# A change to a kernel

A Trainium2 kernel in raw Bass. Each change is traced through the code before it is run; then its result is given, and at the end why.

## The inputs

From the reference program:

~~~python
kernel_name = 'mk_seq_postln_d1_jaxref_r8_ac1e08'
~~~

The reference program's inputs, by name, type and shape:

~~~text
L0_attn_x: float32 [16, 256, 128]
L0_attn_in_w: float32 [128, 256]
L0_attn_in_b: float32 [256]
L0_attn_conv_w: float32 [256, 1, 4]
L0_attn_conv_b: float32 [256]
L0_attn_A_log: float32 [16]
L0_attn_B_mat: float32 [16, 256]
L0_attn_C_mat: float32 [16, 256]
L0_attn_D_vec: float32 [256]
L0_attn_gate_w: float32 [128, 256]
L0_attn_gate_b: float32 [256]
L0_attn_dt1_w: float32 [256, 16]
L0_attn_dt1_b: float32 [16]
L0_attn_dt2_w: float32 [16, 256]
L0_attn_dt2_b: float32 [256]
L0_attn_out_w: float32 [256, 128]
L0_attn_out_b: float32 [128]
L0_ffn_wqkv: float32 [2, 128, 1536]
L0_ffn_q_scale: float32 [2, 64]
L0_ffn_k_scale: float32 [2, 64]
L0_ffn_wo: float32 [2, 512, 128]
L0_ffn_ln_g: float32 [2, 128]
L0_ffn_ln_b: float32 [2, 128]
L0_ffn_w1: float32 [2, 128, 682]
L0_ffn_b1: float32 [2, 682]
L0_ffn_w2: float32 [2, 341, 128]
L0_ffn_b2: float32 [2, 128]
~~~

## The kernel

This version passes the check below. Parts that the changes do not touch are left out, as marked.

~~~python
from contextlib import ExitStack
import concourse.bass as bass
from concourse import mybir
F32 = mybir.dt.float32
BF16 = mybir.dt.bfloat16
ALU = mybir.AluOpType
ACT = mybir.ActivationFunctionType
AX = mybir.AxisListType
P = 128
D = 128
DI = 256
HALF = DI // P
NST = 16
RANK = 16
TAPS = 4
BATCH, SEQ = 16, 256
SEQS = 2
GROUPS = BATCH // SEQS
TOK = SEQS * SEQ
TILES = TOK // P
SEQP = SEQ + 1
LAYERS, HEADS, DH, WIN = 2, 8, 64, 64
INNER = HEADS * DH
PAIRS = HEADS // 2
HID = int(D * 4 * 2 / 3)
CH = [(0, 128), (128, 128), (256, HID - 256)]
NCH = len(CH)
QK_SCALE = 8.0
EPS = 1e-5
A_RING = 3
R_RING = 3
UNITS = LAYERS * TILES
PRELUDE = ("enter", "activate", "rank", "step_size", "skip")
MASKED = -3.0e38
TINY_A = 1e-6
PV = {}
PV_COLS = 0
for _name, _n in (("in_b", HALF), ("gate_b", HALF), ("conv_b", HALF), ("conv_w", HALF * TAPS),
                  ("D", HALF), ("dt1_b", 1), ("dt2_b", HALF), ("B", HALF * NST), ("C", HALF * NST),
                  ("ln_g", LAYERS), ("ln_b", LAYERS), ("b1a", LAYERS * NCH), ("b1g", LAYERS * NCH)):
    PV[_name] = PV_COLS
    PV_COLS += _n
BV = {}
BV_COLS = 0
for _name, _n in (("A_log", NST), ("out_b", D), ("qk_scale", LAYERS * 2 * DH), ("b2", LAYERS * D)):
    BV[_name] = BV_COLS
    BV_COLS += _n
def order(layers):
    states = iter(range(NST))
    for l in layers:
        yield "ffn", "layer_in", (l,)
    for s in range(UNITS + 3):
        yield "ffn", "slot", (s,)
        if s < len(PRELUDE):
            yield "mamba", PRELUDE[s], ()
        else:
            yield "mamba", "state", (next(states),)
        if s == UNITS + 1 and 0 in layers:
            yield "ffn", "norm", (0,)
            yield "mamba", "state", (next(states),)
    if 1 in layers:
        yield "ffn", "norm", (1,)
    for _ in range(4):
        yield "mamba", "state", (next(states),)
    for l in layers:
        yield "ffn", "ffn", (l,)
    for n in states:
        yield "mamba", "state", (n,)
    if 1 in layers:
        yield "ffn", "final", ()
    yield "mamba", "leave", ()
def build(nc, t, out):
    with ExitStack() as ctx:
        def sb(name, shape, dt=F32):
            return ctx.enter_context(nc.sbuf_tensor(name, shape, dt))
        per_group = {}
        def signal(name, per=1):
            semaphore = ctx.enter_context(nc.semaphore(name))
            per_group[id(semaphore)] = per
            return semaphore
        def at(semaphore, g, n=None):
            per = per_group[id(semaphore)]
            return g * per + (per if n is None else n)
        in_w = sb("in_w", [P, DI])
        gate_w = sb("gate_w", [P, DI])
# ... lines 86 to 100 left out
        rope_s = sb("rope_s", [P, LAYERS, 2, 2, DH])
        diag = sb("diag", [P, HALF, NST + 1, P])
        negA = sb("negA", [P, NST])
        rA = sb("rA", [P, NST])
        halfA = sb("halfA", [P, NST])
        tiny = sb("tiny", [P, NST])
        keep = sb("keep", [P, NST])
        expand = sb("expand", [P, NST])
        any_tiny = sb("any_tiny", [P, 1])
        none_tiny = sb("none_tiny", [P, 1])
        flag = sb("flag", [P, 1], mybir.dt.int32)
        wsum = sb("wsum", [P, HALF, NST + 1])
        half_cw = sb("half_cw", [P, HALF * TAPS])
        half_cb = sb("half_cb", [P, HALF])
# ... lines 115 to 122 left out
        th = sb("th", [P, HALF * SEQS, SEQ])
        gate = sb("gate", [P, HALF * SEQS, SEQ])
        u = sb("u", [P, HALF * SEQS, SEQP])
        du = sb("du", [P, HALF * SEQS, SEQP])
        delta = sb("delta", [P, HALF * SEQS, SEQ])
        dt1_s = sb("dt1_s", [RANK, TOK])
        decay = sb("decay", [P, A_RING, HALF * SEQS, SEQP])
        scan = sb("scan", [P, R_RING, HALF * SEQS, SEQP])
        x1 = sb("x1", [P, TILES, D])
        m_st = sb("m_st", [P, TILES, 6])
# ... lines 133 to 164 left out
        Y = [ctx.enter_context(nc.psum_tensor(f"Y{i}", [P, TOK], F32)) for i in range(HALF)]
        M = ctx.enter_context(nc.psum_tensor("M", [P, TOK], F32))
        F = [ctx.enter_context(nc.psum_tensor(f"F{i}", [P, TOK], F32)) for i in range(5)]
        w_in = ctx.enter_context(nc.semaphore("weights_in"))
        out_done = ctx.enter_context(nc.semaphore("out_done"))
        xT_in = ctx.enter_context(nc.semaphore("xT_in"))
        xres_in = ctx.enter_context(nc.semaphore("xres_in"))
# ... lines 172 to 241 left out
        f_var = by_layer("f_var")
# ... lines 243 to 257 left out
        def col(name, i=0, rows=P):
            return pv[0:rows, PV[name] + i:PV[name] + i + 1]
        def seqs(ap):
            return ap.rearrange("p (s l) -> p s l", s=SEQS)
        W_IN = [0]
        def run(eng, mamba, ffn):
            def turn(gm, gs):
                for who, step, args in order([l for l in range(LAYERS) if gs[l] is not None]):
                    if who == "mamba" and gm is not None and step in mamba:
                        mamba[step](gm, *args)
                    if who == "ffn" and step in ffn:
                        ffn[step](gs, *args)
            turn(0, (None, None))
            turn(1, (0, None))
            turn(2, (1, 0))
            with eng.Fori(3, GROUPS) as g:
                turn(g, (g - 1, g - 2))
            turn(None, (GROUPS - 1, GROUPS - 2))
            turn(None, (None, GROUPS - 1))
        def unit(gs, n):
            if 0 <= n < UNITS and gs[n % LAYERS] is not None:
                return n % LAYERS, gs[n % LAYERS], n // LAYERS
            return None
# ... lines 281 to 284 left out
        def _(sp):
            loads = [(in_w[:, :], t["in_w"]), (gate_w[:, :], t["gate_w"]),
                     (dt1_w[:, :, :], t["dt1_w"].rearrange("(h p) r -> p h r", h=HALF)),
                     (dt2_w[:, :], t["dt2_w"]),
                     (pv[:, :], t["pv"]), (bv[:, :], t["bv"].partition_broadcast(P)),
                     (ident[:, :], t["ident"]),
                     (shift[:, :], t["shift"]), (carry[:, :], t["carry"]),
                     (prob[:, 0:2, :], t["mask"]),
                     (rope_c[:, 0], t["rope_c"]), (rope_s[:, 0], t["rope_s"]),
                     (rope_c[:, 1], t["rope_c"]), (rope_s[:, 1], t["rope_s"]),
                     (out_w[:, :, :], t["out_w"].rearrange("(h p) n -> p h n", h=HALF)),
                     (wqkv[:, :, :], t["wqkv"].rearrange("l p n -> p l n")),
                     (wo[:, :, :, :], t["wo"].rearrange("l (c p) n -> p l c n", p=P)),
                     (w1[:, :, :], t["w1"].rearrange("l p n -> p l n"))]
            for l in range(LAYERS):
                loads.append((w2[:, l, 0:2, :], t["w2"][l, 0:2 * P, :].rearrange("(c p) n -> p c n", p=P)))
                loads.append((w2[0:CH[2][1], l, 2, :], t["w2"][l, 2 * P:HID, :]))
            for dst, src in loads:
                sp.dma_start(dst, src).then_inc(w_in, 16)
            W_IN[0] = 16 * len(loads)
            def load_x(g):
                sp.dma_start(xT[:, :], t["xT"][g]).then_inc(xT_in, 16)
                sp.dma_start(xres[:, :, :], t["x"][g].rearrange("(t p) d -> p t d", p=P)).then_inc(xres_in, 16)
            def store(g):
                sp.dma_start(out[g].rearrange("(t p) d -> p t d", p=P), xf[:, 1]).then_inc(out_done, 16)
            load_x(0)
            for g in range(1, 3):
                sp.wait_ge(g_ps, at(g_ps, g, 0))
                sp.wait_ge(x1_sb, at(x1_sb, g, 0))
                load_x(g)
            with sp.Fori(3, GROUPS) as g:
                sp.wait_ge(g_ps, at(g_ps, g, 0))
                sp.wait_ge(x1_sb, at(x1_sb, g, 0))
                load_x(g)
                sp.wait_ge(out_sb, at(out_sb, g - 3))
                store(g - 3)
            for g in range(GROUPS - 3, GROUPS):
                sp.wait_ge(out_sb, at(out_sb, g))
                store(g)
            sp.wait_ge(out_done, 16 * GROUPS)
        @block.gpsimd
        def _(pool):
# ... lines 327 to 329 left out
            pool.wait_ge(w_in, W_IN[0])
            def bias(g):
                pool.wait_ge(xres_in, g * 16 + 16)
                pool.tensor_tensor(xres[:, :, :], xres[:, :, :],
                                       bv[:, BV["out_b"]:BV["out_b"] + D].unsqueeze(1).to_broadcast((P, TILES, D)),
                                       ALU.add).then_inc(xb_sb, 1)
            def rstd(dst, ve, done):
                pool.tensor_tensor(dst[:, :], ve[:, :], expo[:, 0:TILES], ALU.pow).then_inc(done, 1)
            def mamba_norm(g):
                pool.wait_ge(m_var, at(m_var, g))
                rstd(m_rs, m_ve, m_rstd)
            def take(gs, l):
                g = gs[l]
                if l == 0:
                    pool.wait_ge(x1_sb, at(x1_sb, g))
                else:
                    pool.wait_ge(x3_sb[0], at(x3_sb[0], g))
                if not isinstance(g, int) or g > 0:
                    if l == 0:
                        pool.wait_ge(x3_sb[0], at(x3_sb[0], g, 0))
                    else:
                        pool.wait_ge(out_done, g * 16)
                none = zero[:, :].unsqueeze(1).to_broadcast((P, TILES, D))
                if l == 0 and gs[1] is not None:
                    pool.wait_ge(taken[1], at(taken[1], gs[1]))
                pool.tensor_tensor(xf[:, l], (x1, xmid)[l][:, :, :], none, ALU.add).then_inc(taken[l], 1)
                pool.tensor_tensor(x1c[:, l], x1[:, :, :] if l == 0 else x1c[:, 0], none, ALU.add).then_inc(taken[l], 1)
            def rope(gs, n):
                l, g, i = unit(gs, n)
                pool.wait_ge(ssc_sb[l], at(ssc_sb[l], g, i + 1))
                if before(gs, n):
                    lb, gb, ib = before(gs, n)
                    pool.wait_ge(qk_sb[lb], at(qk_sb[lb], gb, ib + 1))
                pool.tensor_tensor(rn[:, :], ssc[:, :], expo[:, 0:2 * HEADS], ALU.pow).then_inc(rn_sb[l], 1)
                pool.wait_ge(rope_mul[l], at(rope_mul[l], g, 2 * i + 2))
                pool.tensor_tensor(qk[:, n % 2], qc[:, :, :], qs[:, :, :], ALU.add).then_inc(rope_add[l], 1)
                pool.wait_ge(rope_add[l], at(rope_add[l], g, i + 1))
                pool.wait_ge(rn_sb[l], at(rn_sb[l], g, i + 1))
                flat = qk[:, n % 2].rearrange("p a (h x) -> p (a h) x", x=DH)
                pool.tensor_tensor(flat, flat, rn[:, :].unsqueeze(2).to_broadcast((P, 2 * HEADS, DH)),
                                   ALU.mult).then_inc(qk_sb[l], 1)
            def slot(gs, s):
                if unit(gs, s):
                    rope(gs, s)
                if s == 1:
                    for l in reversed(range(LAYERS)):
                        if gs[l] is not None:
                            take(gs, l)
            def norm(gs, l):
                g = gs[l]
                pool.wait_ge(f_var[l], at(f_var[l], g))
                rstd(f_rs, f_ve, f_rstd[l])
                pool.wait_ge(hn_sb[l], at(hn_sb[l], g))
                pool.tensor_tensor(xf[:, l], xf[:, l], bv[:, BV["b2"] + l * D:BV["b2"] + (l + 1) * D].unsqueeze(1)
                                   .to_broadcast((P, TILES, D)), ALU.add).then_inc(xb_steps[l], 1)
                pool.wait_ge(xb_steps[l], at(xb_steps[l], g, 1))
                other = x1c[:, 1] if l == 1 else zero[:, :].unsqueeze(1).to_broadcast((P, TILES, D))
                pool.tensor_tensor(xf[:, l], xf[:, l], other, ALU.add).then_inc(xb_steps[l], 1)
            def final(gs):
                pool.wait_ge(z_var, at(z_var, gs[1]))
                rstd(f_rs, f_ve, z_rstd)
            run(pool, {"enter": bias, "leave": mamba_norm}, {"slot": slot, "norm": norm, "final": final})
        @block.scalar
        def _(act):
            act.wait_ge(w_in, W_IN[0])
            act.activation(negA[:, :], bv[:, BV["A_log"]:BV["A_log"] + NST], ACT.Exp).then_inc(a_exp, 1)
            act.wait_ge(setup_done, 1)
            act.wait_ge(zeros_ready, 1)
            def mamba_in(g):
                for h in range(HALF):
                    act.wait_ge(u_ps, at(u_ps, g, h + 1))
                    act.activation(upre[:, h * SEQS:(h + 1) * SEQS, TAPS - 1:], seqs(Y[h][:, :]),
                                       ACT.Identity, bias=col("in_b", h)).then_inc(upre_sb, 1)
                for h in range(HALF):
                    act.wait_ge(g_ps, at(g_ps, g, h + 1))
                    act.activation(gate[:, h * SEQS:(h + 1) * SEQS, :], seqs((M, Y[0])[h][:, :]),
                                       ACT.Identity, bias=half_gb[:, h:h + 1], scale=0.5).then_inc(gh_sb, 1)
            def mamba_silu(g):
                act.wait_ge(gh_sb, at(gh_sb, g))
                act.wait_ge(conv, at(conv, g))
                act.activation(th[:, :, :], hu[:, :, :], ACT.Tanh).then_inc(th_u, 1)
                act.wait_ge(u_sb, at(u_sb, g))
                act.activation(th[:, :, :], gate[:, :, :], ACT.Tanh).then_inc(th_g, 1)
            def mamba_rank(g):
                act.wait_ge(d1_ps, at(d1_ps, g))
                act.activation(dt1_s[:, :], M[0:RANK, :], ACT.Identity, bias=col("dt1_b", 0, RANK)).then_inc(d1_sb, 1)
            def mamba_dt(g):
                act.wait_ge(gate_sb, at(gate_sb, g))
                for h in range(HALF):
                    act.wait_ge(z_ps, at(z_ps, g, h + 1))
                    act.activation(th[:, h * SEQS:(h + 1) * SEQS, :], seqs((Y[1], M)[h][:, :]),
                                       ACT.Abs, bias=col("dt2_b", h)).then_inc(za_sb, 1)
                act.wait_ge(za_sb, at(za_sb, g))
                act.activation(th[:, :, :], th[:, :, :], ACT.Exp, scale=-1.0).then_inc(e_sb, 1)
                act.wait_ge(e_sb, at(e_sb, g))
                act.activation(th[:, :, :], th[:, :, :], ACT.Ln, bias=1.0).then_inc(l_sb, 1)
            def mamba_decay(g, n):
                if n == 0:
                    act.wait_ge(delta_sb, at(delta_sb, g))
                if n >= A_RING:
                    act.wait_ge(scan_sb, at(scan_sb, g, n - A_RING + 1))
                act.activation(decay[:, n % A_RING, :, 1:], delta[:, :, :], ACT.Exp,
                                   scale=negA[:, n:n + 1]).then_inc(decay_sb, 1)
            def layer_in(gs, l):
                act.wait_ge(ht_ps[l], at(ht_ps[l], gs[l]))
                src = F[2 + l]
# ... lines 436 to 438 left out
            def squares(gs, n):
                l, g, i = unit(gs, n)
                if before(gs, n):
                    lb, gb, ib = before(gs, n)
                    act.wait_ge(ss_sb[lb], at(ss_sb[lb], gb, ib + 1))
                for a in range(2):
                    act.wait_ge(qk_ps[l], at(qk_ps[l], g, 2 * i + a + 1))
                    act.activation(sq[:, a, :], F[a][:, :], ACT.Square).then_inc(sq_sb[l], 1)
            def values(gs, n):
                l, g, i = unit(gs, n)
                act.wait_ge(v_ps[l], at(v_ps[l], g, i + 1))
                act.activation(v_odd[:, n % 3, :], F[2][:, :], ACT.Copy)
                if i % 2 == 0:
                    act.activation(v_even[WIN:P, l, 1 + i // 2, :], F[2][WIN:P, :], ACT.Copy)
                act.activation(v_even[0:WIN, l, (i % 2) * (1 + i // 2), :], F[2][0:WIN, :],
                               ACT.Copy).then_inc(v_sb[l], 1)
            def probs_T(gs, n):
                l, g, i = unit(gs, n)
                act.wait_ge(pT_ps[l], at(pT_ps[l], g, 2 * i + 2))
                act.activation(probT[:, 1::2, :], F[4][:, :].rearrange("p (h x) -> p h x", x=P),
                               ACT.Copy).then_inc(pTo_sb[l], 1)
            def qk_T(gs, n):
                l, g, i = unit(gs, n)
                j = i % 2
                act.wait_ge(qkT_ps[l], at(qkT_ps[l], g, 2 * i + 1))
                act.activation(qT[:, n % 2], F[3][:, :].rearrange("p (c x) -> p c x", x=P), ACT.Copy)\
                   .then_inc(qkT_sb[l], 1)
                act.wait_ge(qkT_ps[l], at(qkT_ps[l], g, 2 * i + 2))
                act.activation(kT[:, l, :, WIN + j * P:WIN + (j + 1) * P],
                               F[4][:, :].rearrange("p (c x) -> p c x", x=P), ACT.Copy).then_inc(qkT_sb[l], 1)
            def softmax(gs, n):
                l, g, i = unit(gs, n)
                for a in range(2):
                    act.wait_ge(nmax_sb[l], at(nmax_sb[l], g, 2 * i + a + 1))
                    for c in range(PAIRS):
                        h = 2 * c + a
                        ins = act.activation(prob[:, h, :], F[3 + a][:, c * P:(c + 1) * P], ACT.Exp,
                                             bias=nmax[:, n % 2, h:h + 1], accum_out=den[:, n % 2, h:h + 1])
                    ins.then_inc(prob_sb[l], 1)
            def out_T(gs, n):
                l, g, i = unit(gs, n)
                act.wait_ge(oT_ps[l], at(oT_ps[l], g, i + 1))
                act.activation(oT[:, :, :], F[2][:, :].rearrange("p (c x) -> p c x", x=P), ACT.Copy)\
                   .then_inc(oT_sb[l], 1)
            def slot(gs, s):
                if unit(gs, s):
                    squares(gs, s)
                if unit(gs, s - 2):
                    probs_T(gs, s - 2)
                if unit(gs, s):
                    values(gs, s)
                if unit(gs, s - 1):
                    qk_T(gs, s - 1)
                    softmax(gs, s - 1)
                if unit(gs, s - 2):
                    out_T(gs, s - 2)
            def norm(gs, l):
                act.wait_ge(hnT_ps[l], at(hnT_ps[l], gs[l]))
                act.activation(hnT[:, l, :], F[1][:, :], ACT.Identity, bias=col("ln_b", l),
                               scale=col("ln_g", l)).then_inc(hnT_sb[l], 1)
            def gelus(gs, l):
                g = gs[l]
                if l == 1 and gs[0] is not None:
                    act.wait_ge(w2_ps[0], at(w2_ps[0], gs[0]))
                for c, (_, n) in enumerate(CH):
                    act.wait_ge(up_ps[l], at(up_ps[l], g, 2 * c + 1))
                    act.activation(hid[0:n, c, :], F[(3, 0, 2)[c]][0:n, :], ACT.Gelu,
                                   bias=col("b1g", l * NCH + c, n)).then_inc(gelu_sb[l], 1)
            run(act, {"enter": mamba_in, "activate": mamba_silu, "rank": mamba_rank, "step_size": mamba_dt,
                      "state": mamba_decay},
                {"layer_in": layer_in, "slot": slot, "norm": norm, "ffn": gelus})
        @block.vector
        def _(dve):
            def once(ins, count=[0]):
                count[0] += 1
                ins.then_inc(setup, 1)
                dve.wait_ge(setup, count[0])
            dve.memset(zero[:, :], 0.0)
            dve.memset(u[:, :, 0:1], 0.0)
            dve.memset(du[:, :, 0:1], 0.0)
            dve.memset(decay[:, :, :, 0:1], 0.0)
            dve.memset(upre[:, :, 0:TAPS - 1], 0.0)
            dve.memset(hT[:, :, :, 0:1], 0.0)
# ... lines 522 to 537 left out
            once(dve.tensor_scalar(rA[:, :], rA[:, :], none_tiny[:, :], any_tiny[:, :], ALU.mult, ALU.add))
            w = wsum[:, :, 0:NST]
            once(dve.tensor_tensor(w, pv[:, PV["B"]:PV["B"] + HALF * NST].rearrange("p (h n) -> p h n", h=HALF),
                                   pv[:, PV["C"]:PV["C"] + HALF * NST].rearrange("p (h n) -> p h n", h=HALF), ALU.mult))
            once(dve.tensor_tensor(w, w, rA[:, :].unsqueeze(1).to_broadcast((P, HALF, NST)), ALU.mult))
            once(dve.tensor_reduce(wsum[:, :, NST], w, AX.X, ALU.add))
            once(dve.tensor_scalar(wsum[:, :, NST], wsum[:, :, NST], none_tiny[:, :], None, ALU.mult))
            once(dve.tensor_tensor(wsum[:, :, NST], pv[:, PV["D"]:PV["D"] + HALF], wsum[:, :, NST], ALU.subtract))
            for h in range(HALF):
                for n in range(NST + 1):
                    ins = dve.tensor_scalar(diag[:, h, n, :], ident[:, :], wsum[:, h, n:n + 1], None, ALU.mult)
            once(ins)
# ... lines 550 to 565 left out
            has_tiny = dve.value_load(flag[0:1, 0:1], min_val=0, max_val=1)
            def convolve(g):
                for h in range(HALF):
                    ab = slice(h * SEQS, (h + 1) * SEQS)
# ... lines 570 to 573 left out
                    for c in range(1, TAPS):
                        dve.wait_ge(conv, at(conv, g, k + c))
                        dve.scalar_tensor_tensor(out=hu[:, ab, :], in0=upre[:, ab, c:c + SEQ],
                                                     scalar=half_cw[:, k + c:k + c + 1], in1=hu[:, ab, :],
                                                     op0=ALU.mult, op1=ALU.add).then_inc(conv, 1)
            def activate(g):
                dve.wait_ge(th_u, at(th_u, g))
                dve.scalar_tensor_tensor(out=u[:, :, 1:], in0=th[:, :, :], scalar=1.0, in1=hu[:, :, :],
# ... lines 582 to 586 left out
                dve.tensor_tensor(du[:, :, 1:], u[:, :, 1:], u[:, :, 0:SEQ], ALU.subtract).then_inc(du_sb, 1)
            def step_size(g):
                for h in range(HALF):
                    dve.wait_ge(za_sb, at(za_sb, g, h + 1))
# ... lines 591 to 594 left out
                dve.tensor_tensor(delta[:, :, :], hu[:, :, :], th[:, :, :], ALU.add).then_inc(delta_sb, 1)
            def scan_state(g, n):
                def inputs_ready():
                    if n == 0:
# ... lines 599 to 608 left out
                with dve.Else():
# ... lines 610 to 620 left out
                    dve.tensor_tensor_scan(state, a.rearrange("p a l -> p (a l)"),
                                               du[:, :, :].rearrange("p a l -> p (a l)"), 0.0, ALU.mult, ALU.add).then_inc(scan_sb, 1)
            def gated(g):
                for h in range(HALF):
                    dve.wait_ge(y_ps, at(y_ps, g, h + 1))
                    ab = slice(h * SEQS, (h + 1) * SEQS)
                    dve.tensor_tensor(gate[:, ab, :], seqs(Y[h][:, :]), gate[:, ab, :], ALU.mult).then_inc(yg_sb, 1)
            def normalise(dst, src, mv, rs, sig):
                for i in range(TILES):
                    ins = dve.tensor_scalar(dst[:, i, :], src[:, i, :], mv[:, i, 0:1], rs[:, i:i + 1],
                                            ALU.subtract, ALU.mult)
                ins.then_inc(sig, 1)
            def mamba_out(g):
                dve.wait_ge(mo_ps, at(mo_ps, g))
                dve.wait_ge(xb_sb, at(xb_sb, g))
# ... lines 636 to 648 left out
                dve.wait_ge(m_rstd, at(m_rstd, g))
                if not (isinstance(g, int) and g == 0):
                    dve.wait_ge(taken[0], at(taken[0], g, 0))
                    dve.wait_ge(ht_ps[0], at(ht_ps[0], g, 0))
                normalise(x1, xres, m_mv, m_rs, x1_sb)
            def rope(gs, n):
                l, g, i = unit(gs, n)
                dve.wait_ge(sq_sb[l], at(sq_sb[l], g, 2 * i + 2))
                dve.tensor_reduce(ss[:, :], sq[:, :, :].rearrange("p a (h x) -> p (a h) x", x=DH), AX.X, ALU.add)\
                   .then_inc(ss_sb[l], 1)
                if before(gs, n):
                    lb, gb, ib = before(gs, n)
                    dve.wait_ge(rope_add[lb], at(rope_add[lb], gb, ib + 1))
                for a in range(2):
                    src = F[a][:, :].rearrange("p (h x) -> p h x", x=DH)
                    swap = F[a][:, :].rearrange("p (h b x) -> p h b x", b=2, x=DH // 2)[:, :, ::-1, :]
                    cos = rope_c[:, l, i % 2, a, :].unsqueeze(1).to_broadcast((P, HEADS, DH))
                    sin = rope_s[:, l, i % 2, a, :].rearrange("p (b x) -> p b x", b=2).unsqueeze(1)\
                        .to_broadcast((P, HEADS, 2, DH // 2))
                    dve.tensor_tensor(qc[:, a, :].rearrange("p (h x) -> p h x", x=DH), src, cos, ALU.mult)
                    dve.tensor_tensor(qs[:, a, :].rearrange("p (h b x) -> p h b x", b=2, x=DH // 2),
                                      swap, sin, ALU.mult).then_inc(rope_mul[l], 1)
                    if a == 0:
                        dve.wait_ge(ss_sb[l], at(ss_sb[l], g, i + 1))
                        dve.tensor_scalar(ssc[:, :], ss[:, :], 1e-24, None, ALU.max).then_inc(ssc_sb[l], 1)
            def probs_T(gs, n):
                l, g, i = unit(gs, n)
                dve.wait_ge(pT_ps[l], at(pT_ps[l], g, 2 * i + 1))
                dve.tensor_copy(probT[:, 0::2, :], F[3][:, :].rearrange("p (h x) -> p h x", x=P)).then_inc(pTe_sb[l], 1)
                dve.wait_ge(prob_sb[l], at(prob_sb[l], g, 2 * i + 2))
                dve.reciprocal(rden[:, :], den[:, n % 2, :]).then_inc(rden_sb[l], 1)
            def attended(gs, n):
                l, g, i = unit(gs, n)
                dve.wait_ge(o_ps[l], at(o_ps[l], g, i + 1))
                dve.wait_ge(rden_sb[l], at(rden_sb[l], g, i + 1))
                dve.tensor_tensor(o_s[:, :].rearrange("p (h x) -> p h x", x=DH),
                                  F[2][:, :].rearrange("p (h x) -> p h x", x=DH),
                                  rden[:, :].unsqueeze(2).to_broadcast((P, HEADS, DH)), ALU.mult).then_inc(o_sb[l], 1)
            def row_max(gs, n):
                l, g, i = unit(gs, n)
                for a in range(2):
                    dve.wait_ge(s_ps[l], at(s_ps[l], g, 2 * i + a + 1))
                    dve.tensor_reduce(nmax[:, n % 2, a::2], F[3 + a][:, :].rearrange("p (c x) -> p c x", x=P),
                                      AX.X, ALU.max, negate=True).then_inc(nmax_sb[l], 1)
            def attn_sum(gs, n):
                l, g, i = unit(gs, n)
                dve.wait_ge(wo_ps[l], at(wo_ps[l], g, i + 1))
                if i == 0:
                    dve.wait_ge(taken[l], at(taken[l], g, 1))
                dve.tensor_tensor(xf[:, l, i, :], F[2][:, 0:D], xf[:, l, i, :], ALU.add).then_inc(x2_sb[l], 1)
            def slot(gs, s):
                if unit(gs, s - 3):
                    attn_sum(gs, s - 3)
                if unit(gs, s - 2):
                    probs_T(gs, s - 2)
                if unit(gs, s):
                    rope(gs, s)
                if unit(gs, s - 2):
                    attended(gs, s - 2)
                if unit(gs, s - 1):
                    row_max(gs, s - 1)
            def norm(gs, l):
                g = gs[l]
                late = F[0][:, 0:TILES * D // 2].rearrange("p (t d) -> p t d", t=TILES)
                dve.wait_ge(sh_ps[l], at(sh_ps[l], g))
                for i in range(TILES):
                    dve.bn_stats(f_st[:, i, 0, :], xf[:, l, i, 0:D // 2])
                    ins = dve.bn_stats(f_st[:, i, 1, :], late[:, i, :])
                ins.then_inc(f_stat[l], 1)
                dve.wait_ge(f_stat[l], at(f_stat[l], g))
                dve.memset(tick[:, :], 0.0)
                for i in range(TILES):
                    ins = dve.bn_aggr(f_mv[:, i, :], f_st[:, i, :, :].rearrange("p a b -> p (a b)"))
                ins.then_inc(f_aggr[l], 1)
                dve.wait_ge(f_aggr[l], at(f_aggr[l], g))
                dve.tensor_scalar(f_ve[:, :], f_mv[:, :, 1], EPS, None, ALU.add).then_inc(f_var[l], 1)
                dve.wait_ge(f_rstd[l], at(f_rstd[l], g))
                if l == 1 and gs[0] is not None:
                    dve.wait_ge(hnT_ps[0], at(hnT_ps[0], gs[0]))
                for i in range(TILES):
                    dve.tensor_scalar(hn[:, i, 0:D // 2], xf[:, l, i, 0:D // 2], f_mv[:, i, 0:1], f_rs[:, i:i + 1],
                                      ALU.subtract, ALU.mult)
                    ins = dve.tensor_scalar(hn[:, i, D // 2:], late[:, i, :], f_mv[:, i, 0:1], f_rs[:, i:i + 1],
                                            ALU.subtract, ALU.mult)
                ins.then_inc(hn_sb[l], 1)
            def hidden(gs, l):
                g = gs[l]
                for c, (_, n) in enumerate(CH):
                    dve.wait_ge(up_ps[l], at(up_ps[l], g, 2 * c + 2))
                    dve.wait_ge(gelu_sb[l], at(gelu_sb[l], g, c + 1))
                    dve.scalar_tensor_tensor(out=hid[0:n, c, :], in0=F[(4, 1, 3)[c]][0:n, :],
                                             scalar=col("b1a", l * NCH + c, n), in1=hid[0:n, c, :],
                                             op0=ALU.add, op1=ALU.mult).then_inc(hid_sb[l], 1)
                dve.wait_ge(w2_ps[l], at(w2_ps[l], g))
                dve.wait_ge(xb_steps[l], at(xb_steps[l], g))
                dst = xmid[:, :, :] if l == 0 else xf[:, 1]
                dve.tensor_tensor(dst, F[4][:, :].rearrange("p (t d) -> p t d", d=D), xf[:, l],
                                  ALU.add).then_inc(x3_sb[l], 1)
            def final(gs):
                g = gs[1]
                dve.wait_ge(x3_sb[1], at(x3_sb[1], g))
                for i in range(TILES):
                    ins = dve.bn_stats(f_st[:, i, 0, :], xf[:, 1, i, :])
                ins.then_inc(z_stat, 1)
                dve.wait_ge(z_stat, at(z_stat, g))
                dve.memset(tick[:, :], 0.0)
                for i in range(TILES):
                    ins = dve.bn_aggr(f_mv[:, i, :], f_st[:, i, 0, :])
                ins.then_inc(z_aggr, 1)
                dve.wait_ge(z_aggr, at(z_aggr, g))
                dve.tensor_scalar(f_ve[:, :], f_mv[:, :, 1], EPS, None, ALU.add).then_inc(z_var, 1)
                dve.wait_ge(z_rstd, at(z_rstd, g))
                for i in range(TILES):
                    ins = dve.tensor_scalar(xf[:, 1, i, :], xf[:, 1, i, :], f_mv[:, i, 0:1], f_rs[:, i:i + 1],
                                            ALU.subtract, ALU.mult)
                ins.then_inc(out_sb, 1)
            run(dve, {"enter": convolve, "activate": activate, "step_size": step_size, "state": scan_state,
                      "leave": lambda g: (gated(g), mamba_out(g))},
                {"slot": slot, "norm": norm, "ffn": hidden, "final": final})
        @block.tensor
        def _(pe):
            pe.wait_ge(w_in, W_IN[0])
            pe.wait_ge(setup_done, 1)
            pe.wait_ge(zeros_ready, 1)
            def mm(dst, lhsT, rhs, start=True, stop=True):
                return pe.matmul(dst, lhsT, rhs, start=start, stop=stop, skip_group_check=True)
            def mamba_in(g):
                pe.wait_ge(xT_in, g * 16 + 16)
                if not (isinstance(g, int) and g == 0):
                    pe.wait_ge(yg_sb, at(yg_sb, g, 0))
                    pe.wait_ge(m_sum, at(m_sum, g, 0))
# ... lines 780 to 796 left out
            def mamba_skip(g):
                pe.wait_ge(zr_sb, at(zr_sb, g))
                for h in range(HALF):
                    mm(Y[h][:, :], diag[:, h, NST, :], u[:, h * SEQS:(h + 1) * SEQS, 1:], True, False)
            def mamba_y(g, n):
                pe.wait_ge(scan_sb, at(scan_sb, g, n + 1))
                for h in range(HALF):
                    ins = mm(Y[h][:, :], diag[:, h, n, :], scan[:, n % R_RING, h * SEQS:(h + 1) * SEQS, 1:],
                             False, n == NST - 1)
                    if n == NST - 1:
                        ins.then_inc(y_ps, 1)
                if n < NST - 1:
                    ins.then_inc(scan_used, 1)
            def mamba_out(g):
                pe.wait_ge(yg_sb, at(yg_sb, g))
                for i in range(TILES):
                    s, j = i // 2, i % 2
                    for h in range(HALF):
                        ins = mm(M[:, i * D:(i + 1) * D], gate[:, h * SEQS + s, j * P:(j + 1) * P], out_w[:, h, :],
                                 h == 0, h == HALF - 1)
                ins.then_inc(mo_ps, 1)
            read = [None] * len(F)
            def layer_in(gs, l):
                g = gs[l]
                if l == min(m for m in range(LAYERS) if gs[m] is not None):
                    read[:] = [None] * len(F)
                    last = 0 if gs[1] is None or (isinstance(gs[1], int) and gs[1] == 0) else 1
                    if last or (gs[0] is not None and gs[0] != 0):
                        read[4] = (x3_sb[last], at(x3_sb[last], gs[last], 0))
                src = x1 if l == 0 else xmid
                if l == 0:
                    pe.wait_ge(x1_sb, at(x1_sb, g))
# ... lines 829 to 833 left out
                read[2 + l] = (ht_sb[l], at(ht_sb[l], g))
            def free(bank):
                if read[bank] is not None:
                    pe.wait_ge(*read[bank])
            def project_qk(gs, n):
                l, g, i = unit(gs, n)
                if i == 0:
                    pe.wait_ge(ht_sb[l], at(ht_sb[l], g))
                s, j = i // 2, i % 2
                for a in range(2):
                    free(a)
                    mm(F[a][:, :], hT[:, l, s, j * P:(j + 1) * P],
                       wqkv[:, l, a * INNER:(a + 1) * INNER]).then_inc(qk_ps[l], 1)
                    read[a] = (rope_mul[l], at(rope_mul[l], g, 2 * i + a + 1))
            def project_v(gs, n):
                l, g, i = unit(gs, n)
                s, j = i // 2, i % 2
                free(2)
                mm(F[2][:, :], hT[:, l, s, j * P:(j + 1) * P], wqkv[:, l, 2 * INNER:3 * INNER]).then_inc(v_ps[l], 1)
                read[2] = (v_sb[l], at(v_sb[l], g, i + 1))
            def probs_T(gs, n):
                l, g, i = unit(gs, n)
                for a in range(2):
                    pe.wait_ge(prob_sb[l], at(prob_sb[l], g, 2 * i + a + 1))
                    free(3 + a)
                    for c in range(PAIRS):
                        ins = pe.transpose(F[3 + a][:, c * P:(c + 1) * P], prob[:, 2 * c + a, :], ident[:, :])
                    ins.then_inc(pT_ps[l], 1)
                    done = (pTe_sb, pTo_sb)[a][l]
                    read[3 + a] = (done, at(done, g, i + 1))
            def qk_T(gs, n):
                l, g, i = unit(gs, n)
                pe.wait_ge(qk_sb[l], at(qk_sb[l], g, i + 1))
                for a in range(2):
                    free(3 + a)
                    for c in range(PAIRS):
                        ins = pe.transpose(F[3 + a][:, c * P:(c + 1) * P], qk[:, n % 2, a, c * P:(c + 1) * P],
                                           ident[:, :])
                    ins.then_inc(qkT_ps[l], 1)
                    read[3 + a] = (qkT_sb[l], at(qkT_sb[l], g, 2 * i + a + 1))
            def weighted(gs, n):
                l, g, i = unit(gs, n)
                pe.wait_ge(pTe_sb[l], at(pTe_sb[l], g, i + 1))
                pe.wait_ge(pTo_sb[l], at(pTo_sb[l], g, i + 1))
                free(2)
                for h in range(HEADS):
                    hd = slice(h * DH, (h + 1) * DH)
                    for wd in range(2):
                        v = v_odd[:, n % 3, hd] if wd else v_even[:, l, (i % 2) * (1 + i // 2), hd]
                        ins = mm(F[2][wd * WIN:(wd + 1) * WIN, hd], probT[:, h, wd * WIN:(wd + 1) * WIN], v,
                                 h == 0, h == HEADS - 1)
                ins.then_inc(o_ps[l], 1)
                read[2] = (o_sb[l], at(o_sb[l], g, i + 1))
# ... lines 887 to 904 left out
            def out_T(gs, n):
                l, g, i = unit(gs, n)
                pe.wait_ge(o_sb[l], at(o_sb[l], g, i + 1))
                for c in range(INNER // P):
                    ins = pe.transpose(F[2][:, c * P:(c + 1) * P], o_s[:, c * P:(c + 1) * P], ident[:, :])
                ins.then_inc(oT_ps[l], 1)
                read[2] = (oT_sb[l], at(oT_sb[l], g, i + 1))
            def project_out(gs, n):
                l, g, i = unit(gs, n)
                free(2)
                for c in range(INNER // P):
                    ins = mm(F[2][:, 0:D], oT[:, c, :], wo[:, l, c, :], c == 0, c == INNER // P - 1)
                ins.then_inc(wo_ps[l], 1)
                read[2] = (x2_sb[l], at(x2_sb[l], g, i + 1))
            def slot(gs, s):
                if unit(gs, s):
                    project_qk(gs, s)
                if unit(gs, s - 3):
                    project_out(gs, s - 3)
                if unit(gs, s - 2):
                    probs_T(gs, s - 2)
                if unit(gs, s):
                    project_v(gs, s)
                if unit(gs, s - 1):
                    qk_T(gs, s - 1)
                if unit(gs, s - 2):
                    weighted(gs, s - 2)
                if unit(gs, s - 1):
                    scores(gs, s - 1)
                if unit(gs, s - 2):
                    out_T(gs, s - 2)
            def norm(gs, l):
                g = gs[l]
                pe.wait_ge(x2_sb[l], at(x2_sb[l], g))
                free(0)
                for i in range(TILES):
                    dst = F[0][:, i * D // 2:(i + 1) * D // 2]
                    ins = mm(dst, shift[:, :], xf[:, l, i, D // 2:], True, i % 2 == 0)
                    if i % 2:
                        ins = mm(dst, carry[:, :], xf[:, l, i - 1, D // 2:], False, True)
                ins.then_inc(sh_ps[l], 1)
                read[0] = (hn_sb[l], at(hn_sb[l], g))
            def norm_T(gs, l):
                g = gs[l]
                pe.wait_ge(hn_sb[l], at(hn_sb[l], g))
                free(1)
                for i in range(TILES):
                    ins = pe.transpose(F[1][:, i * P:(i + 1) * P], hn[:, i, :], ident[:, :])
                ins.then_inc(hnT_ps[l], 1)
                read[1] = (hnT_sb[l], at(hnT_sb[l], g))
            def ffn(gs, l):
                g = gs[l]
                pe.wait_ge(hnT_sb[l], at(hnT_sb[l], g))
                for c, (lo, n) in enumerate(CH):
                    gb, ab = (3, 0, 2)[c], (4, 1, 3)[c]
                    free(gb)
                    mm(F[gb][0:n, :], w1[:, l, HID + lo:HID + lo + n], hnT[:, l, :]).then_inc(up_ps[l], 1)
                    read[gb] = (gelu_sb[l], at(gelu_sb[l], g, c + 1))
                    free(ab)
                    mm(F[ab][0:n, :], w1[:, l, lo:lo + n], hnT[:, l, :]).then_inc(up_ps[l], 1)
                    read[ab] = (hid_sb[l], at(hid_sb[l], g, c + 1))
                pe.wait_ge(hid_sb[l], at(hid_sb[l], g))
                for i in range(TILES):
                    for c, (lo, n) in enumerate(CH):
                        ins = mm(F[4][:, i * D:(i + 1) * D], hid[0:n, c, i * P:(i + 1) * P], w2[0:n, l, c, :],
                                 c == 0, c == NCH - 1)
                ins.then_inc(w2_ps[l], 1)
                read[4] = (x3_sb[l], at(x3_sb[l], g))
            run(pe, {"enter": mamba_in, "rank": mamba_rank, "step_size": mamba_z, "skip": mamba_skip,
                     "state": mamba_y, "leave": mamba_out},
                {"layer_in": layer_in, "slot": slot, "norm": lambda gs, l: (norm(gs, l), norm_T(gs, l)), "ffn": ffn})
def _consts():
    import numpy as np
    half = np.arange(0, DH, 2, dtype=np.float32)
    inv = (np.float32(1.0) / np.float32(10000.0) ** (half / np.float32(DH))).astype(np.float32)
    tt = np.arange(SEQ, dtype=np.float32)
    fr = tt[:, None] * inv[None, :]
    fr = np.concatenate([fr, fr], -1)
    base = (half + np.float32(0.4 * DH)) / np.float32(1.4 * DH)
    power = (tt - SEQ // 2) / np.float32(WIN // 2)
# ... lines 985 to 989 left out
    s = np.stack([sin * scale * QK_SCALE, sin / scale], 1)
    tile = lambda a: np.ascontiguousarray(a.reshape(2, P, 2, DH).transpose(1, 0, 2, 3)).astype(np.float32)
    i = np.arange(WIN)[:, None]
    j = np.arange(WIN)[None, :]
    own, before = j <= i, j >= i
# ... lines 995 to 1004 left out
def kernel(**inputs):
    import numpy as np
    import concourse.bacc as bacc
    from concourse.bass_utils import run_bass_kernel_spmd
    a = {k: np.ascontiguousarray(v) for k, v in inputs.items()}
    m = {k[len("L0_attn_"):]: v for k, v in a.items() if k.startswith("L0_attn_")}
    f = {k[len("L0_ffn_"):]: v for k, v in a.items() if k.startswith("L0_ffn_")}
    def halves(v):
        return v.reshape(HALF, P, -1).transpose(1, 0, 2).reshape(P, -1)
# ... lines 1014 to 1032 left out
    t = {k[3:]: nc.dram_tensor(k, v.shape, mybir.dt.from_np(v.dtype), kind="ExternalInput").ap()
         for k, v in arrays.items()}
    out = nc.dram_tensor("out", (GROUPS, TOK, D), F32, kind="ExternalOutput").ap()
# ... lines 1036 to 1039 left out
~~~

## The check

Each version is built for the chip and then run in the instruction-level simulator with its race detector on. The run must end, and the outputs must be finite and agree with the reference within bounds. A version can fail by a data race, a semaphore race, a deadlock, NaN or inf, wrong values, a read of memory that it has not written, or a refusal by the build. The simulator fills memory that was never written with NaN and refuses most reads of bytes that still belong to an earlier tile.

## Change 1, to the kernel above

~~~diff
--- before.py
+++ after.py
@@ -30,7 +30,6 @@
 A_RING = 3
 R_RING = 3
 UNITS = LAYERS * TILES
-PRELUDE = ("enter", "activate", "rank", "step_size", "skip")
 MASKED = -3.0e38
 TINY_A = 1e-6
 PV = {}
@@ -46,29 +45,55 @@
     BV[_name] = BV_COLS
     BV_COLS += _n
 def order(layers):
-    states = iter(range(NST))
+    beats = iter(range(NST + 2))
+    def beat(times=1):
+        for _ in range(times):
+            n = next(beats)
+            for step, m in (("decay", n), ("scan", n - 1), ("sum", n - 2)):
+                if 0 <= m < NST:
+                    yield "mamba", step, (m,)
+    def of(l, *steps):
+        for step in steps:
+            if l in layers:
+                yield "ffn", step, (l,)
     for l in layers:
         yield "ffn", "layer_in", (l,)
     for s in range(UNITS + 3):
-        yield "ffn", "slot", (s,)
-        if s < len(PRELUDE):
-            yield "mamba", PRELUDE[s], ()
-        else:
-            yield "mamba", "state", (next(states),)
-        if s == UNITS + 1 and 0 in layers:
-            yield "ffn", "norm", (0,)
-            yield "mamba", "state", (next(states),)
-    if 1 in layers:
-        yield "ffn", "norm", (1,)
-    for _ in range(4):
-        yield "mamba", "state", (next(states),)
-    for l in layers:
-        yield "ffn", "ffn", (l,)
-    for n in states:
-        yield "mamba", "state", (n,)
-    if 1 in layers:
-        yield "ffn", "final", ()
+        if s == 0:
+            yield "mamba", "enter", ()
+        if s == 1:
+            yield "mamba", "activate", ()
+        if s == 2:
+            yield "mamba", "step_size", ()
+        if s >= 3:
+            yield from beat()
+        if s == UNITS + 2:
+            yield from of(0, "norm_stats")
+            yield from beat()
+        yield "ffn", "slot_front", (s,)
+        if s == 1:
+            yield "mamba", "rank", ()
+        if s == 2:
+            yield "mamba", "skip", ()
+        yield "ffn", "slot_back", (s,)
+    yield from of(0, "normalise")
+    yield from beat()
+    yield from of(0, "norm_T")
+    yield from of(1, "norm_stats")
+    yield from beat(2)
+    yield from of(1, "normalise")
+    yield from beat()
+    yield from of(0, "up")
+    yield from of(1, "norm_T")
+    yield from beat()
+    yield from of(0, "down")
+    yield from beat()
+    yield from of(1, "up")
+    yield from beat(3)
+    yield "mamba", "gate", ()
+    yield from of(1, "down")
     yield "mamba", "leave", ()
+    yield from of(1, "final")
 def build(nc, t, out):
     with ExitStack() as ctx:
         def sb(name, shape, dt=F32):
@@ -368,27 +393,28 @@
                 flat = qk[:, n % 2].rearrange("p a (h x) -> p (a h) x", x=DH)
                 pool.tensor_tensor(flat, flat, rn[:, :].unsqueeze(2).to_broadcast((P, 2 * HEADS, DH)),
                                    ALU.mult).then_inc(qk_sb[l], 1)
-            def slot(gs, s):
+            def slot_front(gs, s):
                 if unit(gs, s):
                     rope(gs, s)
                 if s == 1:
                     for l in reversed(range(LAYERS)):
                         if gs[l] is not None:
                             take(gs, l)
-            def norm(gs, l):
-                g = gs[l]
-                pool.wait_ge(f_var[l], at(f_var[l], g))
+            def norm_stats(gs, l):
+                pool.wait_ge(f_var[l], at(f_var[l], gs[l]))
                 rstd(f_rs, f_ve, f_rstd[l])
+            def residual(gs, l):
+                g = gs[l]
                 pool.wait_ge(hn_sb[l], at(hn_sb[l], g))
                 pool.tensor_tensor(xf[:, l], xf[:, l], bv[:, BV["b2"] + l * D:BV["b2"] + (l + 1) * D].unsqueeze(1)
                                    .to_broadcast((P, TILES, D)), ALU.add).then_inc(xb_steps[l], 1)
                 pool.wait_ge(xb_steps[l], at(xb_steps[l], g, 1))
                 other = x1c[:, 1] if l == 1 else zero[:, :].unsqueeze(1).to_broadcast((P, TILES, D))
                 pool.tensor_tensor(xf[:, l], xf[:, l], other, ALU.add).then_inc(xb_steps[l], 1)
-            def final(gs):
+            def final(gs, l):
                 pool.wait_ge(z_var, at(z_var, gs[1]))
                 rstd(f_rs, f_ve, z_rstd)
-            run(pool, {"enter": bias, "leave": mamba_norm}, {"slot": slot, "norm": norm, "final": final})
+            run(pool, {"enter": bias, "leave": mamba_norm}, {"slot_front": slot_front, "norm_stats": norm_stats, "normalise": residual, "final": final})
         @block.scalar
         def _(act):
             act.wait_ge(w_in, W_IN[0])
@@ -480,7 +506,7 @@
                 act.wait_ge(oT_ps[l], at(oT_ps[l], g, i + 1))
                 act.activation(oT[:, :, :], F[2][:, :].rearrange("p (c x) -> p c x", x=P), ACT.Copy)\
                    .then_inc(oT_sb[l], 1)
-            def slot(gs, s):
+            def slot_front(gs, s):
                 if unit(gs, s):
                     squares(gs, s)
                 if unit(gs, s - 2):
@@ -489,10 +515,12 @@
                     values(gs, s)
                 if unit(gs, s - 1):
                     qk_T(gs, s - 1)
+            def slot_back(gs, s):
+                if unit(gs, s - 1):
                     softmax(gs, s - 1)
                 if unit(gs, s - 2):
                     out_T(gs, s - 2)
-            def norm(gs, l):
+            def norm_T(gs, l):
                 act.wait_ge(hnT_ps[l], at(hnT_ps[l], gs[l]))
                 act.activation(hnT[:, l, :], F[1][:, :], ACT.Identity, bias=col("ln_b", l),
                                scale=col("ln_g", l)).then_inc(hnT_sb[l], 1)
@@ -505,8 +533,9 @@
                     act.activation(hid[0:n, c, :], F[(3, 0, 2)[c]][0:n, :], ACT.Gelu,
                                    bias=col("b1g", l * NCH + c, n)).then_inc(gelu_sb[l], 1)
             run(act, {"enter": mamba_in, "activate": mamba_silu, "rank": mamba_rank, "step_size": mamba_dt,
-                      "state": mamba_decay},
-                {"layer_in": layer_in, "slot": slot, "norm": norm, "ffn": gelus})
+                      "decay": mamba_decay},
+                {"layer_in": layer_in, "slot_front": slot_front, "slot_back": slot_back, "norm_T": norm_T,
+                 "up": gelus})
         @block.vector
         def _(dve):
             def once(ins, count=[0]):
@@ -696,20 +725,21 @@
                 if i == 0:
                     dve.wait_ge(taken[l], at(taken[l], g, 1))
                 dve.tensor_tensor(xf[:, l, i, :], F[2][:, 0:D], xf[:, l, i, :], ALU.add).then_inc(x2_sb[l], 1)
-            def slot(gs, s):
+            def slot_front(gs, s):
                 if unit(gs, s - 3):
                     attn_sum(gs, s - 3)
                 if unit(gs, s - 2):
                     probs_T(gs, s - 2)
                 if unit(gs, s):
                     rope(gs, s)
+            def slot_back(gs, s):
                 if unit(gs, s - 2):
                     attended(gs, s - 2)
                 if unit(gs, s - 1):
                     row_max(gs, s - 1)
-            def norm(gs, l):
-                g = gs[l]
-                late = F[0][:, 0:TILES * D // 2].rearrange("p (t d) -> p t d", t=TILES)
+            late = F[0][:, 0:TILES * D // 2].rearrange("p (t d) -> p t d", t=TILES)
+            def norm_stats(gs, l):
+                g = gs[l]
                 dve.wait_ge(sh_ps[l], at(sh_ps[l], g))
                 for i in range(TILES):
                     dve.bn_stats(f_st[:, i, 0, :], xf[:, l, i, 0:D // 2])
@@ -722,6 +752,8 @@
                 ins.then_inc(f_aggr[l], 1)
                 dve.wait_ge(f_aggr[l], at(f_aggr[l], g))
                 dve.tensor_scalar(f_ve[:, :], f_mv[:, :, 1], EPS, None, ALU.add).then_inc(f_var[l], 1)
+            def layer_norm(gs, l):
+                g = gs[l]
                 dve.wait_ge(f_rstd[l], at(f_rstd[l], g))
                 if l == 1 and gs[0] is not None:
                     dve.wait_ge(hnT_ps[0], at(hnT_ps[0], gs[0]))
@@ -739,12 +771,14 @@
                     dve.scalar_tensor_tensor(out=hid[0:n, c, :], in0=F[(4, 1, 3)[c]][0:n, :],
                                              scalar=col("b1a", l * NCH + c, n), in1=hid[0:n, c, :],
                                              op0=ALU.add, op1=ALU.mult).then_inc(hid_sb[l], 1)
+            def ffn_sum(gs, l):
+                g = gs[l]
                 dve.wait_ge(w2_ps[l], at(w2_ps[l], g))
                 dve.wait_ge(xb_steps[l], at(xb_steps[l], g))
                 dst = xmid[:, :, :] if l == 0 else xf[:, 1]
                 dve.tensor_tensor(dst, F[4][:, :].rearrange("p (t d) -> p t d", d=D), xf[:, l],
                                   ALU.add).then_inc(x3_sb[l], 1)
-            def final(gs):
+            def final(gs, l):
                 g = gs[1]
                 dve.wait_ge(x3_sb[1], at(x3_sb[1], g))
                 for i in range(TILES):
@@ -762,9 +796,10 @@
                     ins = dve.tensor_scalar(xf[:, 1, i, :], xf[:, 1, i, :], f_mv[:, i, 0:1], f_rs[:, i:i + 1],
                                             ALU.subtract, ALU.mult)
                 ins.then_inc(out_sb, 1)
-            run(dve, {"enter": convolve, "activate": activate, "step_size": step_size, "state": scan_state,
-                      "leave": lambda g: (gated(g), mamba_out(g))},
-                {"slot": slot, "norm": norm, "ffn": hidden, "final": final})
+            run(dve, {"enter": convolve, "activate": activate, "step_size": step_size, "scan": scan_state,
+                      "gate": gated, "leave": mamba_out},
+                {"slot_front": slot_front, "slot_back": slot_back, "norm_stats": norm_stats, "normalise": layer_norm,
+                 "up": hidden, "down": ffn_sum, "final": final})
         @block.tensor
         def _(pe):
             pe.wait_ge(w_in, W_IN[0])
@@ -916,7 +951,7 @@
                     ins = mm(F[2][:, 0:D], oT[:, c, :], wo[:, l, c, :], c == 0, c == INNER // P - 1)
                 ins.then_inc(wo_ps[l], 1)
                 read[2] = (x2_sb[l], at(x2_sb[l], g, i + 1))
-            def slot(gs, s):
+            def slot_front(gs, s):
                 if unit(gs, s):
                     project_qk(gs, s)
                 if unit(gs, s - 3):
@@ -927,13 +962,14 @@
                     project_v(gs, s)
                 if unit(gs, s - 1):
                     qk_T(gs, s - 1)
+            def slot_back(gs, s):
                 if unit(gs, s - 2):
                     weighted(gs, s - 2)
                 if unit(gs, s - 1):
                     scores(gs, s - 1)
                 if unit(gs, s - 2):
                     out_T(gs, s - 2)
-            def norm(gs, l):
+            def shifted(gs, l):
                 g = gs[l]
                 pe.wait_ge(x2_sb[l], at(x2_sb[l], g))
                 free(0)
@@ -952,7 +988,7 @@
                     ins = pe.transpose(F[1][:, i * P:(i + 1) * P], hn[:, i, :], ident[:, :])
                 ins.then_inc(hnT_ps[l], 1)
                 read[1] = (hnT_sb[l], at(hnT_sb[l], g))
-            def ffn(gs, l):
+            def ffn_up(gs, l):
                 g = gs[l]
                 pe.wait_ge(hnT_sb[l], at(hnT_sb[l], g))
                 for c, (lo, n) in enumerate(CH):
@@ -963,6 +999,9 @@
                     free(ab)
                     mm(F[ab][0:n, :], w1[:, l, lo:lo + n], hnT[:, l, :]).then_inc(up_ps[l], 1)
                     read[ab] = (hid_sb[l], at(hid_sb[l], g, c + 1))
+            def ffn_down(gs, l):
+                g = gs[l]
+                free(4)
                 pe.wait_ge(hid_sb[l], at(hid_sb[l], g))
                 for i in range(TILES):
                     for c, (lo, n) in enumerate(CH):
@@ -971,8 +1010,9 @@
                 ins.then_inc(w2_ps[l], 1)
                 read[4] = (x3_sb[l], at(x3_sb[l], g))
             run(pe, {"enter": mamba_in, "rank": mamba_rank, "step_size": mamba_z, "skip": mamba_skip,
-                     "state": mamba_y, "leave": mamba_out},
-                {"layer_in": layer_in, "slot": slot, "norm": lambda gs, l: (norm(gs, l), norm_T(gs, l)), "ffn": ffn})
+                     "sum": mamba_y, "gate": mamba_out},
+                {"layer_in": layer_in, "slot_front": slot_front, "slot_back": slot_back, "norm_stats": shifted,
+                 "norm_T": norm_T, "up": ffn_up, "down": ffn_down})
 def _consts():
     import numpy as np
     half = np.arange(0, DH, 2, dtype=np.float32)
~~~

### Trace

1. Hunks in order.
 - Constants: `PRELUDE` goes.
 - `order`: one `state` step becomes a beat of `decay` n, `scan` n-1, `sum` n-2. `slot` splits into front and back, and `norm` and `ffn` split into `norm_stats`, `normalise`, `norm_T`, `up`, `down`. `leave` splits into `gate` and `leave`, and `final` moves behind `leave`.
 - Pool: `norm` becomes `norm_stats` (f_ve, f_rs) and `residual` (xf, x1c, xb_steps), and `final` takes l.
 - Scalar: slot split, `norm` renamed `norm_T`, gelus on `up`, decay on `decay`.
 - Vector: slot split, `late` (F[0]) hoisted, `norm` split, `ffn_sum` cut out of `hidden`, `gated` on `gate`.
 - Tensor: slot split, `shifted` and `norm_T` separate, `ffn_up`, and `ffn_down` with an added `free(4)`. `mamba_y` sits on `sum`, `mamba_out` on `gate`.
 - No shape, buffer or semaphore is new.

2. Does the beat generator cover all states without running dry? `beats = iter(range(NST + 2))` gives 18. UNITS + 3 = 11 slots, so s = 3..10 gives 8, and s = 10 gives one more: 9. Afterwards come 1, 2, 1, 1, 1, 3, which makes 18. Beat 0 yields decay 0. Beat 2 yields decay 2, scan 1, sum 0. Beat 9 yields 9, 8, 7. Beat 17 yields only sum 15. Each of the 16 runs once, and `next` never meets an empty iterator.

3. Do names and arguments match? `of` yields `(l,)`, and both `final(gs, l)` accept it. Pool maps slot_front, norm_stats, normalise, final. Scalar maps layer_in, both slots, norm_T, up. Vector maps both slots, norm_stats, normalise (`layer_norm`), up, down, final. Tensor maps layer_in, both slots, norm_stats, norm_T, up, down. The mamba keys enter, activate, rank, step_size, skip, decay, scan, sum, gate, leave each have their owners. `hidden` keeps its own `g`, and `ffn_sum` and `ffn_down` define theirs. The helper `normalise` for mamba keeps its name, since only a dictionary key shares it.

4. Rings. Decay n waits `at(scan_sb, g, n - A_RING + 1)`: decay 3 at beat 3 needs scan 0, issued at beat 1. Decay 15 at beat 15 needs scan 12 from beat 13. Scan n into `scan[n % 3]` must follow sum n-3: scan 3 is at beat 4, sum 0 at beat 2, so the order is acyclic. The waits inside `scan_state` and `inputs_ready` are left out. Sum n waits `at(scan_sb, g, n + 1)`, one beat after its scan. Across groups, decay 0 waits delta_sb, which Vector increments after the previous scan 15. Scan 0 follows the previous `gated`, which waited y_ps, set by the matmuls of sum 15. No slot is overwritten early.

5. Prelude. The order enter (s=0), activate, rank (s=1), step_size, skip (s=2) is the old one. Decay 0 at s=3 follows step_size. Can skip between the tensor front(2) and back(2) block a cycle? It waits zr_sb, whose increment is in left-out lines. The visible Vector and Scalar step_size parts stand before their front(2), and they need z_ps from the tensor step_size before front(2). Rank stands after front(1), whose qk_T(0) needs the pool's rope(0) and Vector's rope(0), both in front(0). Nothing printed closes a loop.

6. Does any front item need a back item of the same slot? Tensor front(s): `project_v` frees F[2] through x2_sb (attn_sum(s-3), Vector front). `qk_T(s-1)` frees F[3] and F[4] through pTe and pTo, both from fronts. `probs_T(s-2)` waits prob_sb from back(s-1). Pool rope waits ssc_sb and rope_mul from the Vector front. All point backwards or sideways.

7. norm_stats(0) now comes before front(10). Is layer 0 complete? Its last unit is n=6; project_out(6) and attn_sum(6) are in front(9), and `pe.wait_ge(x2_sb[l], at(x2_sb[l], g))` requires all four. F[0] was last written for n=7 at s=7, and `free(0)` waits rope_mul[1]. Then F[0] holds `late` until normalise(0), across slot 10. There unit(10), unit(9) and unit(8) are None and project_out(7) writes F[2], so `late` survives.

8. Who protects `late` and the shared statistics when layer 1 starts? shifted(1) does free(0) = hn_sb[0], so the overwrite follows normalise(0). Vector waits sh_ps[1] before rewriting f_st and f_mv. f_ve was read by the pool before f_rstd[0], waited for in `layer_norm(0)`. The pool's second write of f_rs follows f_var[1], hence normalise(0). hn is rewritten after `dve.wait_ge(hnT_ps[0], ...)`. Final repeats this with z_var and z_rstd; next turn's f_ve write follows the z_rstd wait.

9. Banks through up and down, both layers live. up(0): F[3] and F[4] wait pTe/pTo of n=7; F[0] waits hn_sb[1], so the chunk cannot bury layer 1's `late`; F[1] waits hnT_sb[0]; F[2] waits x2_sb[1]; the second F[3] waits gelu 1. norm_T(1) on F[1] waits hid_sb[0] at 2, incremented in Vector's up(0), one step earlier. down(0): `free(4)` asks hid 1, then all of hid. up(1): F[3] waits hid_sb[0] at 3, F[4] waits x3_sb[0] (Vector down(0) is earlier), F[0] gelu 2, F[1] hnT_sb[1], F[2] gelu 3. Each reader is awaited, so a bank conflict is excluded here.

10. hid: gelus(1) overwrites it. Scalar first does `act.wait_ge(w2_ps[0], ...)`, and tensor's down(0) precedes up(1). The next group's gelus(0) waits up_ps[0]; matmuls complete in program order per the Trainium skill's TensorE page, so down(1) has finished reading. hnT has a half per layer.

11. Turn boundary. layer_in resets `read` and leaves x3_sb on F[4]: for turn g, last=1 and the count is g-2 groups, the latest down(1). Turn 2 has gs=(1,0), last=0, count 1. Banks 0 to 3 were drained by the full hid_sb wait in down(1), or down(0) when layer 1 is absent. Part of layer_in is left out.

12. gate before down(1), final after leave. Vector's gated waits y_ps from beat 17, and tensor mamba_out waits yg_sb, then writes M; Vector leave waits mo_ps. M and Y lie apart from F. Pool leave waits m_var, then final z_var, the same order as Vector. final waits x3_sb[1] from down(1). The next enter waits yg_sb and m_sum before reusing Y and M.

13. Stores. In turn g, take(1) waits out_done at (g-2)*16, needing store g-3. The sync loop at g asks only g_ps and x1_sb of earlier groups and out_sb(g-3), from turn g-1. No cycle. xmid, rewritten in down(0), was released by Vector's wait on taken[1] in attn_sum; turns lacking a layer skip its steps on every engine. x1 is rewritten behind taken[0] and ht_ps[0].

14. Residual: the pool writes xf[:, l] after hn_sb[l], so Vector and tensor reads of the raw values are over; ffn_sum waits the full xb_steps.

15. Weighing: no fault found in printed lines. The riskiest new access is up(0) writing F[0] while layer 1's `late` may be live; `read[0] = (hn_sb[l], at(hn_sb[l], g))` with `free(gb)` closes it. The left-out scan and layer_in waits remain as residual risk. The forecast is that the version should pass.

Verdict before the run: it passes the check (chance of passing: 87 in 100).

### Result

The version passed the check.

## Why change 1 passed

A near version deadlocked:

~~~text
DeadlockException: Deadlock detected!
simulate(): machine quiescent with 40 timeline(s) still parked — deadlock:
  core 0 I-1047: parked on SemWait { wait: SyncWait { sync_type: semaphore, id: 215, ant_name: Some("up_ps0"), wait_mode: sem_ge_imm, wait_value: Some(9), wait_reg: None }, receive_overhead_ns: 8 }
  core 0 I-254: parked on SemWait { wait: SyncWait { sync_type: semaphore, id: 208, ant_name: Some("hn_sb1"), wait_mode: sem_ge_imm, wait_value: Some(1), wait_reg: None }, receive_overhead_ns: 35 }
[cut]
~~~

From that version to this one:

~~~diff
--- before.py
+++ after.py
@@ -82,10 +82,11 @@
     yield from of(1, "norm_stats")
     yield from beat(2)
-    yield from of(0, "up")
     yield from of(1, "normalise")
     yield from beat()
+    yield from of(0, "up")
+    yield from of(1, "norm_T")
+    yield from beat()
     yield from of(0, "down")
-    yield from of(1, "norm_T")
-    yield from beat(2)
+    yield from beat()
     yield from of(1, "up")
     yield from beat(3)
~~~

The tightest place is tensor's `up` for layer 0. Its chunk 1 reuses F[0], which still holds layer 1's `late` from `shifted`. There `free(gb)` waits `read[0] = (hn_sb[l], at(hn_sb[l], g))`, that is hn_sb1, incremented only by Vector's `layer_norm` for layer 1. The wait protects the data, but it can be met only if Vector reaches that step before `hidden` for layer 0.

This version yields `of(1, "normalise")` ahead of `of(0, "up")`. The near version had them reversed. Vector then stood first in `hidden`, which waits for up_ps0 matmuls that tensor could not issue.

The message fits turn 2, where `gs` is (1, 0). One timeline is parked on hn_sb1 at 1, layer 1's group 0: tensor in `free(0)` or the pool in `residual` for layer 1, which waits for the same value. Another is parked on up_ps0 at 9: Scalar's gelu of chunk 1, 6 + 3, with six increments per group; so tensor had not completed the first matmul of chunk 1, the one behind `free(0)`. Vector's own wait falls in the cut part, so its place is inferred from the code.

Turn 1 has no layer 1 and cannot close the loop. The original kernel ran `norm` for layer 1 before any `ffn`, which gave the same protection. The deciding rule comes from the code: each engine issues its steps in the order of `order`, so a producer's step must precede any step that waits on work gated by it. The printed part of the message fits it.

On a chip. No chip run of this version is shown, and a pass in the simulator leaves that open.

The trace in hindsight. The forecast was right. Step 9 decided it: F[0] in `up` for layer 0 "waits hn_sb[1]", and step 15 names that line as the riskiest access. Both treat the wait as protection of `late`. Neither says that the same wait needs Vector's `normalise` for layer 1 to come before its `up` for layer 0, which is what the near version broke; step 9 checks such an order only for hid_sb[0] at 2 and x3_sb[0]. The recounts hold: 9 + 9 = 18 beats, and x3_sb count 1 in turn 2. Steps 4, 5 and 11 leaned on left-out parts of `scan_state`, the zr_sb producer and `layer_in`; the pass settles in the simulator, for the paths that the run executed, that these close no loop.

To carry over. When steps of two layers are interleaved over shared PSUM banks, take each bank wait that crosses layers and check that the engine which increments it reaches that step before any step of its own that waits on the blocked matmuls.
